# A change to a kernel

A Trainium2 kernel in raw Bass. Each change is traced through the code before it is run; then its result is given, and at the end why.

## The inputs

The reference program's inputs, by name, type and shape:

~~~text
x: float32 [8, 128, 512]
ctx_4096: float32 [8, 128, 512]
mask_BxSxS2_ff1: float32 [8, 128, 128]
L0_attn_Wq: float32 [512, 512]
L0_attn_bq: float32 [512]
L0_attn_Wk: float32 [512, 512]
L0_attn_bk: float32 [512]
L0_attn_Wv: float32 [512, 512]
L0_attn_bv: float32 [512]
L0_attn_Wo: float32 [512, 512]
L0_attn_bo: float32 [512]
L0_xattn_wq: float32 [512, 4096]
L0_xattn_wk: float32 [512, 1024]
L0_xattn_wv: float32 [512, 1024]
L0_xattn_wo: float32 [4096, 512]
L0_ffn_gate_qweight: int32 [64, 1376]
L0_ffn_gate_scales: float16 [4, 1376]
L0_ffn_gate_zeros: int32 [4, 172]
L0_ffn_up_qweight: int32 [64, 1376]
L0_ffn_up_scales: float16 [4, 1376]
L0_ffn_up_zeros: int32 [4, 172]
L0_ffn_down_qweight: int32 [172, 512]
L0_ffn_down_scales: float16 [11, 512]
L0_ffn_down_zeros: int32 [11, 64]
~~~

## The kernel

This version passes the check below. Parts that the changes do not touch are left out, as marked.

~~~python
from contextlib import ExitStack
import numpy as np
import concourse.bass as bass
from concourse import mybir
ALU = mybir.AluOpType
ACT = mybir.ActivationFunctionType
AX_X = mybir.AxisListType.X
F32 = mybir.dt.float32
F16 = mybir.dt.float16
BF16 = mybir.dt.bfloat16
I32 = mybir.dt.int32
P = 128
NB, S, D = 8, 128, 512
T = NB * S
NK = D // P
HALF = 512
NHALF = T // HALF
BH = HALF // S
H1, HD1 = 32, 16
HC = P // HD1
G, QH, DK = 8, 4, 128
INTER, GS, PACK = 1376, 128, 8
NI = -(-INTER // P)
IPAD = NI * P
EPS = 1e-5
E_X = 6
E_W = 8
E_QK = 6
E_V1 = 6
E_P = 8
E_Q2 = 9
E_V2 = 7
E_I = 3
NEG = -(2.0 ** 100)
def decoder_kernel(nc, x, xT, ctxT, mask, wqT, wkT, wvT, woT, bq, bk, bv, bo, xwq, xwk, xwv, xwo,
                   gq, gs, gz, uq, us, uz, dq, ds, dz, ident_d, tri_d, hmask_d, cosq_d, sinq_d, cosk_d,
                   sink_d, shq_d, shz_d, out):
    with ExitStack() as ctx:
        def sem(name):
            return ctx.enter_context(nc.semaphore(name))
        def sb(name, shape, dt, stack=ctx):
            return stack.enter_context(nc.sbuf_tensor(name, shape, dt))
        bank = [ctx.enter_context(nc.psum_tensor(f"bank{i}", [P, 512], F32)) for i in range(8)]
        res = sb("res", [P, NB, D], F32)
        aTh = sb("aTh", [P, NK, T], F16)
        aTl = sb("aTl", [P, NK, T], F16)
# ... lines 47 to 62 left out
        sinq = sb("sinq", [P, S], F32)
        cosk = sb("cosk", [P, S], F32)
        sink = sb("sink", [P, S], F32)
        shq = sb("shq", [P, 1], I32)
        shz = sb("shz", [P, PACK], I32)
        lnst = sb("lnst", [P, 2, 6], F32)
        lnmv = sb("lnmv", [P, 2, 2], F32)
        lnsd = sb("lnsd", [P, 2, 2], F32)
        s1 = ExitStack()
# ... lines 72 to 123 left out
        s3 = ExitStack()
        wdh = sb("wdh", [P, NI, D], F16, s3)
        wdl = sb("wdl", [P, NI, D], F16, s3)
        inh = sb("inh", [P, NI, T], F16, s3)
        inl = sb("inl", [P, NI, T], F16, s3)
        qst = sb("qst", [P, 3, 512], I32, s3)
        sst = sb("sst", [P, 3, 512], F16, s3)
        zst = sb("zst", [P, 3, 512 // PACK], I32, s3)
        nib = sb("nib", [P, 512], I32, s3)
        znb = sb("znb", [P, 512], I32, s3)
        dif = sb("dif", [P, 512], F32, s3)
        deq = sb("deq", [P, 3, 512], F32, s3)
        wgh = sb("wgh", [P, 2, 512], F16, s3)
        wgl = sb("wgl", [P, 2, 512], F16, s3)
        sig = sb("sig", [P, NHALF, HALF], F32, s3)
        gated = sb("gated", [P, NHALF, HALF], F32, s3)
        yh = sb("yh", [P, 2, D], F16, s3)
        s3.close()
        const_in, act_in, w1_in, wo1_in = sem("const_in"), sem("act_in"), sem("w1_in"), sem("wo1_in")
        xT_hi, xT_lo, cT_hi, cT_lo = sem("xT_hi"), sem("xT_lo"), sem("cT_hi"), sem("cT_lo")
        consts_ready, res_ready = sem("consts_ready"), sem("res_ready")
        scaled_bias, bias_now, wo1_hi, wo1_ready = sem("scaled_bias"), sem("bias_now"), sem("wo1_hi"), sem("wo1_ready")
        w1_hi, w1_lo = sem("w1_hi"), sem("w1_lo")
        k1_psum, q1_psum, v1_psum = sem("k1_psum"), sem("q1_psum"), sem("v1_psum")
# ... lines 148 to 155 left out
        xt_psum, xt_hi, xt_lo = sem("xt_psum"), sem("xt_hi"), sem("xt_lo")
# ... lines 157 to 160 left out
        c_s, c_nmax, c_ebias, c_exp = sem("c_s"), sem("c_nmax"), sem("c_ebias"), sem("c_exp")
        c_rden, c_pnrm, c_t, c_pT_hi, c_pT_lo = sem("c_rden"), sem("c_pnrm"), sem("c_t"), sem("c_pT_hi"), sem("c_pT_lo")
        c_pv, c_o_hi, c_o_lo, c_wo, c_acc = sem("c_pv"), sem("c_o_hi"), sem("c_o_lo"), sem("c_wo"), sem("c_acc")
        f_in, f_nib, f_zsh, f_znb, f_dif, f_deq = sem("f_in"), sem("f_nib"), sem("f_zsh"), sem("f_znb"), sem("f_dif"), sem("f_deq")
        f_whi, f_wlo, f_dhi, f_dlo = sem("f_whi"), sem("f_wlo"), sem("f_dhi"), sem("f_dlo")
        f_gate, f_up, f_sig, f_gated, f_inter, f_ihi, f_ilo = (
            sem("f_gate"), sem("f_up"), sem("f_sig"), sem("f_gated"), sem("f_inter"), sem("f_ihi"), sem("f_ilo"))
        f_y, f_y16, out_done = sem("f_y"), sem("f_y16"), sem("out_done")
        NCONST = 16
        UB = 2 * BH
        UC = NHALF * UB
        TILES = NHALF * (1 + QH)
        def split_products(pe, out_ap, ah, al, bh, bl, first, last):
            pe.matmul(out_ap, ah, bh, start=first, stop=False)
            pe.matmul(out_ap, ah, bl, start=False, stop=False)
            return pe.matmul(out_ap, al, bh, start=False, stop=last)
        block = ctx.enter_context(nc.Block())
        @block.sync
        def _(sp):
            sp.dma_start(stT[:, :, :], xT.rearrange("(k p) t -> p k t", p=P)).then_inc(act_in, 16)
            consts = [(ident, ident_d), (tri_f, tri_d), (hmask, hmask_d), (cosq, cosq_d), (sinq, sinq_d),
                      (cosk, cosk_d), (sink, sink_d), (shq, shq_d), (shz, shz_d)]
            with nc.allow_non_contiguous_dma("bias columns"):
                for dst, src in consts:
                    sp.dma_start(dst[:, :], src).then_inc(const_in, 16)
                for i, src in enumerate((bq, bk, bv)):
                    sp.dma_start(bcol[:, i, :], src.rearrange("(c p) -> p c", p=P)).then_inc(const_in, 16)
                sp.dma_start(bo_bc[:, :], bo.partition_broadcast(P)).then_inc(const_in, 16)
                sp.dma_start(mask_f[:, :, :], mask.rearrange("b q k -> q b k")).then_inc(const_in, 16)
                sp.dma_start(res[:, :, :], x.rearrange("b t d -> t b d")).then_inc(const_in, 16)
                sp.dma_start(woTs[:, :, :], woT.rearrange("(k p) n -> p k n", p=P)).then_inc(const_in, 16)
            with sp.Fori(0, NK) as c:
                sp.wait_ge(w1_lo, c * 3)
                for i, w in enumerate((wqT, wkT, wvT)):
                    sp.dma_start(w1s[:, i, :, :],
                                 w.rearrange("(k p) n -> p k n", p=P)[:, :, bass.ds(c * P, P)]).then_inc(w1_in, 16)
            sp.wait_ge(xT_lo, NK)
            sp.dma_start(stT[:, :, :], ctxT.rearrange("(k p) t -> p k t", p=P)).then_inc(act_in, 16)
            sp.wait_ge(xt_lo, NB)
            with sp.Fori(0, G) as g:
                sp.wait_ge(x2_lo, g * 4)
                sp.dma_start(xks[:, :, :], xwk.rearrange("(k p) n -> p k n", p=P)[:, :, bass.ds(g * DK, DK)]).then_inc(x2_in, 16)
                sp.dma_start(xqs[:, :, :], xwq.rearrange("(k p) n -> p k n", p=P)[:, :, bass.ds(g * QH * DK, QH * DK)]).then_inc(x2_in, 16)
                sp.dma_start(xvs[:, :, :], xwv.rearrange("(k p) n -> p k n", p=P)[:, :, bass.ds(g * DK, DK)]).then_inc(x2_in, 16)
                sp.dma_start(xos[:, :, :], xwo.rearrange("(h p) n -> p h n", p=P)[:, bass.ds(g * QH, QH), :]).then_inc(x2_in, 16)
            sp.wait_ge(xt_lo, 2 * NB)
            with sp.Fori(0, NI) as i:
                sp.wait_ge(f_deq, i * 3)
                for m, (qw, sc, zw) in enumerate(((gq, gs, gz), (uq, us, uz), (dq, ds, dz))):
                    sp.dma_start(qst[:, m, :], qw[i]).then_inc(f_in, 16)
                    sp.dma_start(sst[:, m, :], sc[i].partition_broadcast(P)).then_inc(f_in, 16)
                    sp.dma_start(zst[:, m, :], zw[i].partition_broadcast(P)).then_inc(f_in, 16)
            for b in range(NB):
                sp.wait_ge(ln_out, 2 * NB + b + 1)
                sp.dma_start(out[b], res[:, b, :]).then_inc(out_done, 16)
            sp.wait_ge(out_done, 16 * NB)
        @block.gpsimd
        def _(pool):
            pool.wait_ge(const_in, 16 * NCONST)
            nc.gpsimd.tensor_copy(identb[:, :], ident[:, :]).then_inc(consts_ready, 1)
            nc.gpsimd.tensor_copy(tri[:, :], tri_f[:, :]).then_inc(consts_ready, 1)
            for b in range(NB):
                nc.gpsimd.tensor_tensor(res[:, b, :], res[:, b, :], bo_bc[:, :], ALU.add).then_inc(res_ready, 1)
            def by_batch(table):
                return table[:, :].unsqueeze(1).to_broadcast([P, BH, S])
            def as_batches(tile):
                return tile.rearrange("p (b t) -> p b t", b=BH)
            with pool.Fori(0, G) as g:
                def rotate(n, table):
                    i = n % 2
                    pool.wait_ge(tile_raw, g * TILES + n + 1)
                    nc.gpsimd.tensor_tensor(as_batches(rcos[:, i, :]), as_batches(rawt[:, i, :]), by_batch(table),
                                            ALU.mult).then_inc(tile_cos, 1)
                    pool.wait_ge(tile_cos, g * TILES + n + 1)
                    pool.wait_ge(tile_sin, g * TILES + n + 1)
                    nc.gpsimd.tensor_tensor(rcos[:, i, :], rcos[:, i, :], rsin[:, i, :], ALU.add).then_inc(tile_rot, 1)
                for half in range(NHALF):
                    for n in range(1 + QH):
                        rotate(half * (1 + QH) + n, cosk if n == 0 else cosq)
        @block.scalar
        def _(act):
            def split_hi(dst, src, e):
                return nc.scalar.activation(dst, src, ACT.Copy, scale=2.0 ** e)
# ... lines 244 to 271 left out
                    def base(n):
                        return c * UC + half * UB + n
# ... lines 274 to 292 left out
            def layer_norm_tail(first, stage):
                for b in range(NB):
                    act.wait_ge(ln_mv, first + b + 1)
                    nc.scalar.activation(lnsd[:, b % 2, 0:1], lnmv[:, b % 2, 1:2], ACT.Sqrt).then_inc(ln_sd, 1)
                    if stage:
                        act.wait_ge(xt_psum, first + b + 1)
                        split_hi(aTh[:, :, b * S:(b + 1) * S], bank[2 + b % 2][:, :].rearrange("p (k t) -> p k t", k=NK),
                                 E_X).then_inc(xt_hi, 1)
# ... lines 301 to 304 left out
            with act.Fori(0, G) as g:
# ... lines 306 to 315 left out
                def attend(u):
                    def exps(n):
                        act.wait_ge(c_ebias, g * NB + n + 1)
                        if n >= 2:
                            act.wait_ge(c_pnrm, g * NB + n - 1)
                        for j in range(QH):
                            last = nc.scalar.activation(prob[:, n % 2, j * S:(j + 1) * S],
                                                        bank[2 + n % 2][:, j * S:(j + 1) * S], ACT.Exp,
                                                        bias=ebias[:, n % 2, j:j + 1], scale=2.0 ** (-E_QK - E_Q2),
                                                        accum_out=den2[:, n % 2, j:j + 1])
                        last.then_inc(c_exp, 1)
                    def p_hi(n):
                        act.wait_ge(c_t, g * NB + n + 1)
                        if n >= 2:
                            act.wait_ge(c_pv, g * NB + n - 1)
                        split_hi(pTh[:, n % 2, :], bank[4][:, :], E_P).then_inc(c_pT_hi, 1)
                    def o_hi(n):
                        act.wait_ge(c_pv, g * NB + n + 1)
                        if n >= 2:
                            act.wait_ge(c_wo, g * NB + n - 1)
                        split_hi(o2h[:, n % 2, :, :], bank[5][:, :].rearrange("p (h t) -> p h t", h=QH),
                                 E_V2 - E_P - E_V2).then_inc(c_o_hi, 1)
                    if u < NB:
                        exps(u)
                    if 1 <= u <= NB:
                        p_hi(u - 1)
                    if 2 <= u <= NB + 1:
                        o_hi(u - 2)
                for half in range(NHALF):
# ... lines 345 to 347 left out
                    split_hi(v2h[:, half * BH:(half + 1) * BH, :], bank[6 + half][:, :].rearrange("p (b d) -> p b d", b=BH),
                             E_V2 - E_X - E_W).then_inc(v2_hi, 1)
                for u in range(NB + 2):
                    attend(u)
            layer_norm_tail(NB, True)
            with act.Fori(0, NI) as i:
                for m in range(2):
                    act.wait_ge(f_deq, i * 3 + m + 1)
                    act.wait_ge(f_up if m else f_gate, i * NHALF)
                    split_hi(wgh[:, m, :], deq[:, m, :], E_W).then_inc(f_whi, 1)
                for half in range(NHALF):
                    act.wait_ge(f_gate, i * NHALF + half + 1)
                    act.wait_ge(f_gated, i * NHALF + half)
                    nc.scalar.activation(sig[:, half, :], bank[2 * half][:, :], ACT.Sigmoid,
                                         scale=2.0 ** (-E_X - E_W)).then_inc(f_sig, 1)
            layer_norm_tail(2 * NB, False)
        @block.vector
        def _(dve):
            def split_lo(dst, src, hi, e):
                return nc.vector.scalar_tensor_tensor(out=dst, in0=src, scalar=2.0 ** e, in1=hi,
                                                      op0=ALU.mult, op1=ALU.subtract)
            nc.vector.memset(v1h[:, :, :, HD1:HD1 + 1], 1.0).then_inc(consts_ready, 1)
            for k in range(NK):
                dve.wait_ge(xT_hi, k + 1)
                split_lo(aTl[:, k, :], stT[:, k, :], aTh[:, k, :], E_X).then_inc(xT_lo, 1)
            dve.wait_ge(const_in, 16 * NCONST)
            nc.vector.tensor_scalar(mbias[:, :, :], mask_f[:, :, :], 0.0, NEG, ALU.is_equal,
                                    ALU.mult).then_inc(consts_ready, 1)
            for k in range(NK):
                dve.wait_ge(wo1_hi, k + 1)
                split_lo(woTl[:, k, :], woTs[:, k, :], woTh[:, k, :], E_W).then_inc(wo1_ready, 1)
            dve.wait_ge(scaled_bias, 3)
            with dve.Fori(0, NK) as c:
# ... lines 381 to 388 left out
                for half in range(NHALF):
# ... lines 390 to 407 left out
                    def base(n):
                        return c * UC + half * UB + n
# ... lines 410 to 434 left out
                    for n in range(UB + 2):
# ... lines 436 to 439 left out
                        if n >= 3 and n % 2 == 1:
                            normalise((n - 3) // 2)
                    dve.wait_ge(oT_psum, n1 * BH)
                    nc.vector.tensor_scalar(oTh[:, bass.ds(c, 1), half * HALF:(half + 1) * HALF],
                                            bank[6][:, :].unsqueeze(1), bnow[:, 2:3], None, ALU.add).then_inc(oT_hi, 1)
                    dve.wait_ge(oT_hi, n1)
                    nc.vector.scalar_tensor_tensor(
                        out=oTl[:, bass.ds(c, 1), half * HALF:(half + 1) * HALF], in0=bank[6][:, :].unsqueeze(1),
                        scalar=bnow[:, 2:3], in1=oTh[:, bass.ds(c, 1), half * HALF:(half + 1) * HALF],
                        op0=ALU.add, op1=ALU.subtract).then_inc(oT_lo, 1)
            for k in range(NK):
                dve.wait_ge(cT_hi, k + 1)
                split_lo(cTl[:, k, :], stT[:, k, :], cTh[:, k, :], E_X).then_inc(cT_lo, 1)
            def layer_norm(first, add_psum, stage):
                for b in range(NB):
                    i = b % 2
                    r = res[:, b, :]
                    done = first + b + 1
                    if add_psum:
                        add_psum(b)
                    nc.vector.bn_stats(lnst[:, i, :], r).then_inc(ln_stat, 1)
                    dve.wait_ge(ln_stat, done)
                    nc.vector.bn_aggr(lnmv[:, i, :], lnst[:, i, :]).then_inc(ln_rs, 1)
                    dve.wait_ge(ln_rs, 3 * (done - 1) + 1)
                    nc.vector.tensor_scalar(lnmv[:, i, 1:2], lnmv[:, i, 1:2], EPS, None, ALU.add).then_inc(ln_mv, 1)
                    dve.wait_ge(ln_sd, done)
                    nc.vector.reciprocal(lnsd[:, i, 1:2], lnsd[:, i, 0:1]).then_inc(ln_rs, 1)
                    dve.wait_ge(ln_rs, 3 * (done - 1) + 2)
                    dve.wait_ge(ln_mv, done)
                    nc.vector.tensor_scalar(r, r, lnmv[:, i, 0:1], lnsd[:, i, 1:2], ALU.subtract,
                                            ALU.mult).then_inc(ln_out, 1)
                    dve.wait_ge(ln_out, done)
                    nc.vector.tensor_copy(lnst[:, i, 0:1], lnsd[:, i, 1:2]).then_inc(ln_rs, 1)
                    dve.wait_ge(ln_rs, 3 * done)
                    if stage:
                        dve.wait_ge(xt_hi, done)
                        split_lo(aTl[:, :, b * S:(b + 1) * S], bank[2 + i][:, :].rearrange("p (k t) -> p k t", k=NK),
                                 aTh[:, :, b * S:(b + 1) * S], E_X).then_inc(xt_lo, 1)
            def add_self(b):
                dve.wait_ge(y_psum, b + 1)
                dve.wait_ge(res_ready, b + 1)
                nc.vector.scalar_tensor_tensor(out=res[:, b, :], in0=bank[b % 2][:, :], scalar=2.0 ** (-E_V1 - E_W),
                                               in1=res[:, b, :], op0=ALU.mult, op1=ALU.add).then_inc(ln_sum, 1)
                dve.wait_ge(ln_sum, b + 1)
            layer_norm(0, add_self, True)
# ... lines 485 to 542 left out
                def add_out(n):
                    dve.wait_ge(c_wo, g * NB + n + 1)
                    nc.vector.scalar_tensor_tensor(out=res[:, n, :], in0=bank[6 + n % 2][:, :], scalar=2.0 ** (-E_V2 - E_W),
                                                   in1=res[:, n, :], op0=ALU.mult, op1=ALU.add).then_inc(c_acc, 1)
# ... lines 547 to 554 left out
                    if n >= 3:
                        add_out(n - 3)
            dve.wait_ge(c_acc, G * NB)
            layer_norm(NB, None, True)
            with dve.Fori(0, NI) as i:
                for m in range(3):
                    done = i * 3 + m
                    if m == 0:
                        dve.wait_ge(f_in, (i + 1) * 144)
                    nc.vector.tensor_scalar(nib[:, :], qst[:, m, :], shq[:, 0:1], 15, ALU.logical_shift_right,
                                            ALU.bitwise_and).then_inc(f_nib, 1)
                    nc.vector.tensor_tensor(znb[:, :].rearrange("p (w j) -> p w j", j=PACK),
                                            zst[:, m, :].unsqueeze(2).to_broadcast([P, 512 // PACK, PACK]),
                                            shz[:, :].unsqueeze(1).to_broadcast([P, 512 // PACK, PACK]),
                                            ALU.logical_shift_right).then_inc(f_zsh, 1)
                    dve.wait_ge(f_zsh, done + 1)
                    nc.vector.tensor_scalar(znb[:, :], znb[:, :], 15, None, ALU.bitwise_and).then_inc(f_znb, 1)
                    dve.wait_ge(f_nib, done + 1)
                    dve.wait_ge(f_znb, done + 1)
                    nc.vector.tensor_tensor(dif[:, :], nib[:, :], znb[:, :], ALU.subtract).then_inc(f_dif, 1)
                    dve.wait_ge(f_dif, done + 1)
                    dve.wait_ge(f_wlo if m < 2 else f_dlo, (i * 2 + m) if m < 2 else i)
                    nc.vector.scalar_tensor_tensor(out=deq[:, m, :], in0=dif[:, :], scalar=-1.0, in1=sst[:, m, :],
                                                   op0=ALU.add, op1=ALU.mult).then_inc(f_deq, 1)
                    dve.wait_ge(f_deq, done + 1)
                    if m < 2:
                        dve.wait_ge(f_whi, i * 2 + m + 1)
                        split_lo(wgl[:, m, :], deq[:, m, :], wgh[:, m, :], E_W).then_inc(f_wlo, 1)
                    else:
                        nc.vector.tensor_scalar(wdh[:, bass.ds(i, 1), :], deq[:, 2, :].unsqueeze(1), 2.0 ** E_W, None,
                                                ALU.mult).then_inc(f_dhi, 1)
                        dve.wait_ge(f_dhi, i + 1)
                        split_lo(wdl[:, bass.ds(i, 1), :], deq[:, 2, :].unsqueeze(1), wdh[:, bass.ds(i, 1), :],
                                 E_W).then_inc(f_dlo, 1)
                for half in range(NHALF):
                    n = i * NHALF + half
                    dve.wait_ge(f_sig, n + 1)
                    dve.wait_ge(f_ilo, n)
                    nc.vector.tensor_tensor(gated[:, half, :], bank[2 * half][:, :], sig[:, half, :],
                                            ALU.mult).then_inc(f_gated, 1)
                    dve.wait_ge(f_gated, n + 1)
                    dve.wait_ge(f_up, n + 1)
                    nc.vector.scalar_tensor_tensor(out=gated[:, half, :], in0=bank[2 * half + 1][:, :],
                                                   scalar=2.0 ** (E_I - 2 * E_X - 2 * E_W), in1=gated[:, half, :],
                                                   op0=ALU.mult, op1=ALU.mult).then_inc(f_inter, 1)
                    dve.wait_ge(f_inter, n + 1)
                    nc.vector.tensor_scalar(inh[:, bass.ds(i, 1), half * HALF:(half + 1) * HALF],
                                            gated[:, half, :].unsqueeze(1), 1.0, None, ALU.mult).then_inc(f_ihi, 1)
                    dve.wait_ge(f_ihi, n + 1)
                    nc.vector.tensor_tensor(inl[:, bass.ds(i, 1), half * HALF:(half + 1) * HALF],
                                            gated[:, half, :].unsqueeze(1),
                                            inh[:, bass.ds(i, 1), half * HALF:(half + 1) * HALF],
                                            ALU.subtract).then_inc(f_ilo, 1)
            def add_ffn(b):
                dve.wait_ge(f_y, b + 1)
                nc.vector.tensor_scalar(yh[:, b % 2, :], bank[4 + b % 2][:, :], 2.0 ** (-E_I - E_W), None,
                                        ALU.mult).then_inc(f_y16, 1)
                dve.wait_ge(f_y16, b + 1)
                nc.vector.tensor_tensor(res[:, b, :], res[:, b, :], yh[:, b % 2, :], ALU.add).then_inc(ln_sum, 1)
                dve.wait_ge(ln_sum, NB + b + 1)
            layer_norm(2 * NB, add_ffn, False)
        @block.tensor
        def _(pe):
# ... lines 618 to 620 left out
            def project(dst, wh, wl, xh, xl, cols):
                for k in range(NK):
                    last = split_products(pe_, dst, wh[k], wl[k], xh[:, k, cols], xl[:, k, cols], k == 0, k == NK - 1)
                return last
# ... lines 625 to 644 left out
                    def base(n):
                        return c * UC + half * UB + n
# ... lines 647 to 693 left out
            def turn_stream(first, b):
                pe.wait_ge(ln_out, first + b + 1)
                if b >= 2:
                    pe.wait_ge(xt_lo, first + b - 1)
                for k in range(NK):
                    last = pe_.transpose(bank[2 + b % 2][:, k * P:(k + 1) * P], res[:, b, k * P:(k + 1) * P], ident[:, :])
                last.then_inc(xt_psum, 1)
# ... lines 701 to 763 left out
                def merge(n):
                    pe.wait_ge(c_o_lo, g * NB + n + 1)
                    if n >= 2:
                        pe.wait_ge(c_acc, g * NB + n - 1)
                    for h in range(QH):
                        last = split_products(pe_, bank[6 + n % 2][:, :], o2h[:, n % 2, h, :], o2l[:, n % 2, h, :],
                                              xoh[:, h, :], xol[:, h, :], h == 0, h == QH - 1)
                    last.then_inc(c_wo, 1)
# ... lines 772 to 779 left out
                        merge(n - 3)
            for b in range(NB):
                turn_stream(NB, b)
            pe.wait_ge(xt_lo, 2 * NB)
            with pe.Fori(0, NI) as i:
                for half in range(NHALF):
                    cols = slice(half * HALF, (half + 1) * HALF)
                    for m, done in ((0, f_gate), (1, f_up)):
                        if half == 0:
                            pe.wait_ge(f_wlo, i * 2 + m + 1)
                        pe.wait_ge(f_inter, i * NHALF + half)
                        project(bank[2 * half + m][:, :], [wgh[:, m, k * P:(k + 1) * P] for k in range(NK)],
                                [wgl[:, m, k * P:(k + 1) * P] for k in range(NK)], aTh, aTl, cols).then_inc(done, 1)
            pe.wait_ge(f_ilo, NI * NHALF)
            pe.wait_ge(f_dlo, NI)
            for b in range(NB):
                if b >= 2:
                    pe.wait_ge(f_y16, b - 1)
                for k in range(NI):
                    last = split_products(pe_, bank[4 + b % 2][:, :], inh[:, k, b * S:(b + 1) * S], inl[:, k, b * S:(b + 1) * S],
                                          wdh[:, k, :], wdl[:, k, :], k == 0, k == NI - 1)
                last.then_inc(f_y, 1)
def constants():
    ar = np.arange
    inv = (1.0 / np.float32(10000.0) ** (ar(0, DK, 2, dtype=np.float32) / np.float32(DK))).astype(np.float32)
    ang = (ar(S, dtype=np.float32)[None, :] * inv[:, None]).astype(np.float32)
    cos, sin = np.cos(ang).astype(np.float32), np.sin(ang).astype(np.float32)
    cos = np.concatenate([cos, cos], 0)
    sin = np.concatenate([sin, -sin], 0)
    root = np.float32(1.0 / np.sqrt(DK))
    part = ar(P)
    return {
        "ident": np.eye(P, dtype=np.float32),
        "tri": np.where(part[None, :] > part[:, None], np.float32(NEG), np.float32(0)).astype(np.float32),
        "hmask": (part[:, None] // HD1 == ar(HC)[None, :]).astype(np.float32),
        "cosq": cos * root, "sinq": sin * root, "cosk": cos, "sink": sin,
        "shq": (4 * (part % PACK)).astype(np.int32)[:, None],
        "shz": np.tile((4 * ar(PACK)).astype(np.int32)[None, :], (P, 1)),
    }
def layout(inputs):
    a = {k: np.asarray(v) for k, v in inputs.items()}
    r = {
        "x": a["x"], "xT": a["x"].reshape(T, D).T, "ctxT": a["ctx_4096"].reshape(T, D).T,
        "mask": a["mask_BxSxS2_ff1"],
        "wqT": a["L0_attn_Wq"].T, "wkT": a["L0_attn_Wk"].T, "wvT": a["L0_attn_Wv"].T, "woT": a["L0_attn_Wo"].T,
        "bq": a["L0_attn_bq"], "bk": a["L0_attn_bk"], "bv": a["L0_attn_bv"], "bo": a["L0_attn_bo"],
        "xwq": a["L0_xattn_wq"], "xwk": a["L0_xattn_wk"], "xwv": a["L0_xattn_wv"], "xwo": a["L0_xattn_wo"],
    }
    def rows(q):
        return np.repeat(q, PACK, axis=0)
    for s, name in (("g", "gate"), ("u", "up")):
        q, sc, z = (a[f"L0_ffn_{name}_{w}"] for w in ("qweight", "scales", "zeros"))
        q = np.pad(rows(q), ((0, 0), (0, IPAD - INTER)))
        sc = np.pad(sc, ((0, 0), (0, IPAD - INTER)))
        z = np.pad(z, ((0, 0), (0, (IPAD - INTER) // PACK)))
        r[s + "q"] = q.reshape(NK, P, NI, P).transpose(2, 1, 0, 3).reshape(NI, P, NK * P)
        r[s + "s"] = sc.reshape(NK, NI, P).transpose(1, 0, 2).reshape(NI, NK * P)
        r[s + "z"] = z.reshape(NK, NI, P // PACK).transpose(1, 0, 2).reshape(NI, NK * P // PACK)
    q = np.pad(rows(a["L0_ffn_down_qweight"]), ((0, IPAD - INTER), (0, 0)))
    r["dq"] = q.reshape(NI, P, D)
    r["ds"], r["dz"] = a["L0_ffn_down_scales"], a["L0_ffn_down_zeros"]
    return r
_ARGS = ["x", "xT", "ctxT", "mask", "wqT", "wkT", "wvT", "woT", "bq", "bk", "bv", "bo", "xwq", "xwk", "xwv", "xwo",
         "gq", "gs", "gz", "uq", "us", "uz", "dq", "ds", "dz",
         "ident", "tri", "hmask", "cosq", "sinq", "cosk", "sink", "shq", "shz"]
def kernel(**inputs):
    import concourse.bacc as bacc
    from concourse.bass_utils import run_bass_kernel_spmd
    nc = bacc.Bacc("TRN2", target_bir_lowering=False, num_devices=1)
    data = {**layout(inputs), **constants()}
    arrays, args = {}, []
    for name in _ARGS:
        arrays[f"in_{name}"] = np.ascontiguousarray(data[name])
        args.append(nc.dram_tensor(f"in_{name}", arrays[f"in_{name}"].shape,
                                   mybir.dt.from_np(arrays[f"in_{name}"].dtype), kind="ExternalInput").ap())
    out = nc.dram_tensor("out", (NB, S, D), F32, kind="ExternalOutput").ap()
    decoder_kernel(nc, *args, out)
    return run_bass_kernel_spmd(nc, [arrays], core_ids=[0]).results[0]["out"]
~~~

## The check

Each version is built for the chip and then run in the instruction-level simulator with its race detector on. The run must end, and the outputs must be finite and agree with the reference within bounds. A version can fail by a data race, a semaphore race, a deadlock, NaN or inf, wrong values, a read of memory that it has not written, or a refusal by the build. The simulator fills memory that was never written with NaN and refuses most reads of bytes that still belong to an earlier tile. The race detector takes semaphore waits and drains, with what follows from them, as order. Queue order serves between TensorE's matmuls and transposes, except in the row-tile case below; on another engine it does not order a compute instruction's write after an earlier compute instruction's read, whatever the distance. It also counts as data races, when nothing orders them, two engines on one PSUM bank and 32-partition quadrant, reads included; two matmuls from different row tiles of one tiling mode into one bank and quadrant; and two Pool instructions in which different Q7 cores both read or both write the same 16 partitions, the cores being counted from each operand's start partition. A wait on an engine's compute instruction covers its earlier compute instructions. Most reads of SBUF or PSUM bytes last written under another tensor's name are refused, padding included.

## Change 1, to the kernel above

~~~diff
--- before.py
+++ after.py
@@ -9,6 +9,7 @@
 F16 = mybir.dt.float16
 BF16 = mybir.dt.bfloat16
 I32 = mybir.dt.int32
+U16 = mybir.dt.uint16
 P = 128
 NB, S, D = 8, 128, 512
 T = NB * S
@@ -21,6 +22,7 @@
 G, QH, DK = 8, 4, 128
 INTER, GS, PACK = 1376, 128, 8
 NI = -(-INTER // P)
+NR = 3 * NI
 IPAD = NI * P
 EPS = 1e-5
 E_X = 6
@@ -32,8 +34,9 @@
 E_V2 = 7
 E_I = 3
 NEG = -(2.0 ** 100)
+SIX_BITS = 0xFFE0
 def decoder_kernel(nc, x, xT, ctxT, mask, wqT, wkT, wvT, woT, bq, bk, bv, bo, xwq, xwk, xwv, xwo,
-                   gq, gs, gz, uq, us, uz, dq, ds, dz, ident_d, tri_d, hmask_d, cosq_d, sinq_d, cosk_d,
+                   fq, fs, fz, scratch, ident_d, tri_d, hmask_d, cosq_d, sinq_d, cosk_d,
                    sink_d, shq_d, shz_d, out):
     with ExitStack() as ctx:
         def sem(name):
@@ -63,8 +66,21 @@
         sinq = sb("sinq", [P, S], F32)
         cosk = sb("cosk", [P, S], F32)
         sink = sb("sink", [P, S], F32)
-        shq = sb("shq", [P, 1], I32)
+        shq = sb("shq", [P, 1], U16)
         shz = sb("shz", [P, PACK], I32)
+        tz = sb("tz", [NR, D // PACK], I32)
+        ts = sb("ts", [NR, D], F16)
+        znb = sb("znb", [NR, D], I32)
+        z1 = sb("z1", [NR, D], F16)
+        sw = sb("sw", [NR, D], F16)
+        sa = sb("sa", [NR, D], F16)
+        sl = sb("sl", [NR, D], F16)
+        qst = sb("qst", [P, 2, 3 * D], U16)
+        tst = sb("tst", [P, 2, 3, 3 * D], F16)
+        nib = sb("nib", [P, 3 * D], U16)
+        dif = sb("dif", [P, 3 * D], F16)
+        wgh = sb("wgh", [P, 2, 2, D], F16)
+        wgl = sb("wgl", [P, 2, 2, D], F16)
         lnst = sb("lnst", [P, 2, 6], F32)
         lnmv = sb("lnmv", [P, 2, 2], F32)
         lnsd = sb("lnsd", [P, 2, 2], F32)
@@ -126,21 +142,13 @@
         wdl = sb("wdl", [P, NI, D], F16, s3)
         inh = sb("inh", [P, NI, T], F16, s3)
         inl = sb("inl", [P, NI, T], F16, s3)
-        qst = sb("qst", [P, 3, 512], I32, s3)
-        sst = sb("sst", [P, 3, 512], F16, s3)
-        zst = sb("zst", [P, 3, 512 // PACK], I32, s3)
-        nib = sb("nib", [P, 512], I32, s3)
-        znb = sb("znb", [P, 512], I32, s3)
-        dif = sb("dif", [P, 512], F32, s3)
-        deq = sb("deq", [P, 3, 512], F32, s3)
-        wgh = sb("wgh", [P, 2, 512], F16, s3)
-        wgl = sb("wgl", [P, 2, 512], F16, s3)
         sig = sb("sig", [P, NHALF, HALF], F32, s3)
         gated = sb("gated", [P, NHALF, HALF], F32, s3)
         yh = sb("yh", [P, 2, D], F16, s3)
         s3.close()
         const_in, act_in, w1_in, wo1_in = sem("const_in"), sem("act_in"), sem("w1_in"), sem("wo1_in")
         xT_hi, xT_lo, cT_hi, cT_lo = sem("xT_hi"), sem("xT_lo"), sem("cT_hi"), sem("cT_lo")
+        shz_in = sem("shz_in")
         consts_ready, res_ready = sem("consts_ready"), sem("res_ready")
         scaled_bias, bias_now, wo1_hi, wo1_ready = sem("scaled_bias"), sem("bias_now"), sem("wo1_hi"), sem("wo1_ready")
         w1_hi, w1_lo = sem("w1_hi"), sem("w1_lo")
@@ -161,12 +169,12 @@
         c_s, c_nmax, c_ebias, c_exp = sem("c_s"), sem("c_nmax"), sem("c_ebias"), sem("c_exp")
         c_rden, c_pnrm, c_t, c_pT_hi, c_pT_lo = sem("c_rden"), sem("c_pnrm"), sem("c_t"), sem("c_pT_hi"), sem("c_pT_lo")
         c_pv, c_o_hi, c_o_lo, c_wo, c_acc = sem("c_pv"), sem("c_o_hi"), sem("c_o_lo"), sem("c_wo"), sem("c_acc")
-        f_in, f_nib, f_zsh, f_znb, f_dif, f_deq = sem("f_in"), sem("f_nib"), sem("f_zsh"), sem("f_znb"), sem("f_dif"), sem("f_deq")
-        f_whi, f_wlo, f_dhi, f_dlo = sem("f_whi"), sem("f_wlo"), sem("f_dhi"), sem("f_dlo")
+        tab_in, tab_step, tab_ready, tab_out = sem("tab_in"), sem("tab_step"), sem("tab_ready"), sem("tab_out")
+        codes_in, f_nib, f_dif, f_wlo, f_dlo = [sem("codes_in0"), sem("codes_in1")], sem("f_nib"), sem("f_dif"), sem("f_wlo"), sem("f_dlo")
         f_gate, f_up, f_sig, f_gated, f_inter, f_ihi, f_ilo = (
             sem("f_gate"), sem("f_up"), sem("f_sig"), sem("f_gated"), sem("f_inter"), sem("f_ihi"), sem("f_ilo"))
         f_y, f_y16, out_done = sem("f_y"), sem("f_y16"), sem("out_done")
-        NCONST = 16
+        NCONST = 15
         UB = 2 * BH
         UC = NHALF * UB
         TILES = NHALF * (1 + QH)
@@ -177,9 +185,12 @@
         block = ctx.enter_context(nc.Block())
         @block.sync
         def _(sp):
+            sp.dma_start(shz[:, :], shz_d).then_inc(shz_in, 16)
+            sp.dma_start(tz[:, :], fz).then_inc(tab_in, 16)
+            sp.dma_start(ts[:, :], fs).then_inc(tab_in, 16)
             sp.dma_start(stT[:, :, :], xT.rearrange("(k p) t -> p k t", p=P)).then_inc(act_in, 16)
             consts = [(ident, ident_d), (tri_f, tri_d), (hmask, hmask_d), (cosq, cosq_d), (sinq, sinq_d),
-                      (cosk, cosk_d), (sink, sink_d), (shq, shq_d), (shz, shz_d)]
+                      (cosk, cosk_d), (sink, sink_d), (shq, shq_d)]
             with nc.allow_non_contiguous_dma("bias columns"):
                 for dst, src in consts:
                     sp.dma_start(dst[:, :], src).then_inc(const_in, 16)
@@ -194,6 +205,9 @@
                 for i, w in enumerate((wqT, wkT, wvT)):
                     sp.dma_start(w1s[:, i, :, :],
                                  w.rearrange("(k p) n -> p k n", p=P)[:, :, bass.ds(c * P, P)]).then_inc(w1_in, 16)
+            sp.wait_ge(tab_ready, 3)
+            for t, src in enumerate((z1, sa, sl)):
+                sp.dma_start(scratch[t], src[:, :]).then_inc(tab_out, 16)
             sp.wait_ge(xT_lo, NK)
             sp.dma_start(stT[:, :, :], ctxT.rearrange("(k p) t -> p k t", p=P)).then_inc(act_in, 16)
             sp.wait_ge(xt_lo, NB)
@@ -203,13 +217,17 @@
                 sp.dma_start(xqs[:, :, :], xwq.rearrange("(k p) n -> p k n", p=P)[:, :, bass.ds(g * QH * DK, QH * DK)]).then_inc(x2_in, 16)
                 sp.dma_start(xvs[:, :, :], xwv.rearrange("(k p) n -> p k n", p=P)[:, :, bass.ds(g * DK, DK)]).then_inc(x2_in, 16)
                 sp.dma_start(xos[:, :, :], xwo.rearrange("(h p) n -> p h n", p=P)[:, bass.ds(g * QH, QH), :]).then_inc(x2_in, 16)
-            sp.wait_ge(xt_lo, 2 * NB)
-            with sp.Fori(0, NI) as i:
-                sp.wait_ge(f_deq, i * 3)
-                for m, (qw, sc, zw) in enumerate(((gq, gs, gz), (uq, us, uz), (dq, ds, dz))):
-                    sp.dma_start(qst[:, m, :], qw[i]).then_inc(f_in, 16)
-                    sp.dma_start(sst[:, m, :], sc[i].partition_broadcast(P)).then_inc(f_in, 16)
-                    sp.dma_start(zst[:, m, :], zw[i].partition_broadcast(P)).then_inc(f_in, 16)
+            def load_codes(i):
+                if i >= 2:
+                    sp.wait_ge(f_wlo, i - 1)
+                    sp.wait_ge(f_dlo, i - 1)
+                sp.dma_start(qst[:, i % 2, :].rearrange("p (m n) -> p m n", m=3),
+                             fq[i].rearrange("m p n -> p m n")).then_inc(codes_in[i % 2], 16)
+                sp.dma_start(tst[:, i % 2, :, :],
+                             scratch[:, 3 * i:3 * i + 3, :].rearrange("t m n -> t (m n)").partition_broadcast(P)).then_inc(codes_in[i % 2], 16)
+            sp.wait_ge(tab_out, 48)
+            for i in range(NI):
+                load_codes(i)
             for b in range(NB):
                 sp.wait_ge(ln_out, 2 * NB + b + 1)
                 sp.dma_start(out[b], res[:, b, :]).then_inc(out_done, 16)
@@ -350,16 +368,21 @@
                 for u in range(NB + 2):
                     attend(u)
             layer_norm_tail(NB, True)
-            with act.Fori(0, NI) as i:
-                for m in range(2):
-                    act.wait_ge(f_deq, i * 3 + m + 1)
-                    act.wait_ge(f_up if m else f_gate, i * NHALF)
-                    split_hi(wgh[:, m, :], deq[:, m, :], E_W).then_inc(f_whi, 1)
+            def gate_sigmoid(i, half):
+                n = i * NHALF + half
+                act.wait_ge(f_gate, n + 1)
+                if i >= 1:
+                    act.wait_ge(f_gated, n - 1)
+                nc.scalar.activation(sig[:, half, :], bank[2 * half][:, :], ACT.Sigmoid,
+                                     scale=2.0 ** (-E_X - E_W)).then_inc(f_sig, 1)
+            def inter_hi(i, half):
+                act.wait_ge(f_inter, i * NHALF + half + 1)
+                nc.scalar.activation(inh[:, i, half * HALF:(half + 1) * HALF], gated[:, half, :],
+                                     ACT.Copy).then_inc(f_ihi, 1)
+            for i in range(NI):
                 for half in range(NHALF):
-                    act.wait_ge(f_gate, i * NHALF + half + 1)
-                    act.wait_ge(f_gated, i * NHALF + half)
-                    nc.scalar.activation(sig[:, half, :], bank[2 * half][:, :], ACT.Sigmoid,
-                                         scale=2.0 ** (-E_X - E_W)).then_inc(f_sig, 1)
+                    gate_sigmoid(i, half)
+                    inter_hi(i, half)
             layer_norm_tail(2 * NB, False)
         @block.vector
         def _(dve):
@@ -367,6 +390,23 @@
                 return nc.vector.scalar_tensor_tensor(out=dst, in0=src, scalar=2.0 ** e, in1=hi,
                                                       op0=ALU.mult, op1=ALU.subtract)
             nc.vector.memset(v1h[:, :, :, HD1:HD1 + 1], 1.0).then_inc(consts_ready, 1)
+            def tables():
+                dve.wait_ge(shz_in, 16)
+                dve.wait_ge(tab_in, 32)
+                nc.vector.tensor_tensor(znb[:, :].rearrange("r (w j) -> r w j", j=PACK),
+                                        tz[:, :].unsqueeze(2).to_broadcast([NR, D // PACK, PACK]),
+                                        shz[0:NR, :].unsqueeze(1).to_broadcast([NR, D // PACK, PACK]),
+                                        ALU.logical_shift_right).then_inc(tab_step, 1)
+                nc.vector.tensor_scalar(sw[:, :], ts[:, :], 2.0 ** E_W, None, ALU.mult).then_inc(tab_step, 1)
+                dve.wait_ge(tab_step, 2)
+                nc.vector.tensor_scalar(znb[:, :], znb[:, :], 15, None, ALU.bitwise_and).then_inc(tab_step, 1)
+                nc.vector.tensor_scalar(sa[:, :].bitcast(U16), sw[:, :].bitcast(U16), SIX_BITS, None,
+                                        ALU.bitwise_and).then_inc(tab_ready, 1)
+                dve.wait_ge(tab_step, 3)
+                nc.vector.tensor_scalar(z1[:, :], znb[:, :], 1.0, None, ALU.add).then_inc(tab_ready, 1)
+                dve.wait_ge(tab_ready, 2)
+                nc.vector.tensor_tensor(sl[:, :], sw[:, :], sa[:, :], ALU.subtract).then_inc(tab_ready, 1)
+            tables()
             for k in range(NK):
                 dve.wait_ge(xT_hi, k + 1)
                 split_lo(aTl[:, k, :], stT[:, k, :], aTh[:, k, :], E_X).then_inc(xT_lo, 1)
@@ -450,7 +490,7 @@
             for k in range(NK):
                 dve.wait_ge(cT_hi, k + 1)
                 split_lo(cTl[:, k, :], stT[:, k, :], cTh[:, k, :], E_X).then_inc(cT_lo, 1)
-            def layer_norm(first, add_psum, stage):
+            def layer_norm(first, add_psum, stage, between=None):
                 for b in range(NB):
                     i = b % 2
                     r = res[:, b, :]
@@ -475,6 +515,8 @@
                         dve.wait_ge(xt_hi, done)
                         split_lo(aTl[:, :, b * S:(b + 1) * S], bank[2 + i][:, :].rearrange("p (k t) -> p k t", k=NK),
                                  aTh[:, :, b * S:(b + 1) * S], E_X).then_inc(xt_lo, 1)
+                    if between:
+                        between(b)
             def add_self(b):
                 dve.wait_ge(y_psum, b + 1)
                 dve.wait_ge(res_ready, b + 1)
@@ -555,56 +597,61 @@
                     if n >= 3:
                         add_out(n - 3)
             dve.wait_ge(c_acc, G * NB)
-            layer_norm(NB, None, True)
-            with dve.Fori(0, NI) as i:
-                for m in range(3):
-                    done = i * 3 + m
-                    if m == 0:
-                        dve.wait_ge(f_in, (i + 1) * 144)
-                    nc.vector.tensor_scalar(nib[:, :], qst[:, m, :], shq[:, 0:1], 15, ALU.logical_shift_right,
-                                            ALU.bitwise_and).then_inc(f_nib, 1)
-                    nc.vector.tensor_tensor(znb[:, :].rearrange("p (w j) -> p w j", j=PACK),
-                                            zst[:, m, :].unsqueeze(2).to_broadcast([P, 512 // PACK, PACK]),
-                                            shz[:, :].unsqueeze(1).to_broadcast([P, 512 // PACK, PACK]),
-                                            ALU.logical_shift_right).then_inc(f_zsh, 1)
-                    dve.wait_ge(f_zsh, done + 1)
-                    nc.vector.tensor_scalar(znb[:, :], znb[:, :], 15, None, ALU.bitwise_and).then_inc(f_znb, 1)
-                    dve.wait_ge(f_nib, done + 1)
-                    dve.wait_ge(f_znb, done + 1)
-                    nc.vector.tensor_tensor(dif[:, :], nib[:, :], znb[:, :], ALU.subtract).then_inc(f_dif, 1)
-                    dve.wait_ge(f_dif, done + 1)
-                    dve.wait_ge(f_wlo if m < 2 else f_dlo, (i * 2 + m) if m < 2 else i)
-                    nc.vector.scalar_tensor_tensor(out=deq[:, m, :], in0=dif[:, :], scalar=-1.0, in1=sst[:, m, :],
-                                                   op0=ALU.add, op1=ALU.mult).then_inc(f_deq, 1)
-                    dve.wait_ge(f_deq, done + 1)
-                    if m < 2:
-                        dve.wait_ge(f_whi, i * 2 + m + 1)
-                        split_lo(wgl[:, m, :], deq[:, m, :], wgh[:, m, :], E_W).then_inc(f_wlo, 1)
-                    else:
-                        nc.vector.tensor_scalar(wdh[:, bass.ds(i, 1), :], deq[:, 2, :].unsqueeze(1), 2.0 ** E_W, None,
-                                                ALU.mult).then_inc(f_dhi, 1)
-                        dve.wait_ge(f_dhi, i + 1)
-                        split_lo(wdl[:, bass.ds(i, 1), :], deq[:, 2, :].unsqueeze(1), wdh[:, bass.ds(i, 1), :],
-                                 E_W).then_inc(f_dlo, 1)
-                for half in range(NHALF):
-                    n = i * NHALF + half
-                    dve.wait_ge(f_sig, n + 1)
-                    dve.wait_ge(f_ilo, n)
-                    nc.vector.tensor_tensor(gated[:, half, :], bank[2 * half][:, :], sig[:, half, :],
-                                            ALU.mult).then_inc(f_gated, 1)
-                    dve.wait_ge(f_gated, n + 1)
-                    dve.wait_ge(f_up, n + 1)
-                    nc.vector.scalar_tensor_tensor(out=gated[:, half, :], in0=bank[2 * half + 1][:, :],
-                                                   scalar=2.0 ** (E_I - 2 * E_X - 2 * E_W), in1=gated[:, half, :],
-                                                   op0=ALU.mult, op1=ALU.mult).then_inc(f_inter, 1)
-                    dve.wait_ge(f_inter, n + 1)
-                    nc.vector.tensor_scalar(inh[:, bass.ds(i, 1), half * HALF:(half + 1) * HALF],
-                                            gated[:, half, :].unsqueeze(1), 1.0, None, ALU.mult).then_inc(f_ihi, 1)
-                    dve.wait_ge(f_ihi, n + 1)
-                    nc.vector.tensor_tensor(inl[:, bass.ds(i, 1), half * HALF:(half + 1) * HALF],
-                                            gated[:, half, :].unsqueeze(1),
-                                            inh[:, bass.ds(i, 1), half * HALF:(half + 1) * HALF],
-                                            ALU.subtract).then_inc(f_ilo, 1)
+            def codes(i):
+                dve.wait_ge(codes_in[i % 2], 32 * (i // 2 + 1))
+                nc.vector.tensor_scalar(nib[:, :], qst[:, i % 2, :], shq[:, 0:1], 15, ALU.logical_shift_right,
+                                        ALU.bitwise_and).then_inc(f_nib, 1)
+                dve.wait_ge(f_nib, i + 1)
+                if i >= 1:
+                    dve.wait_ge(f_dlo, i)
+                nc.vector.tensor_tensor(dif[:, :], nib[:, :], tst[:, i % 2, 0, :], ALU.subtract).then_inc(f_dif, 1)
+                dve.wait_ge(f_dif, i + 1)
+            def gate_up_weights(i):
+                if i >= 2:
+                    dve.wait_ge(f_up, (i - 1) * NHALF)
+                for t, dst in ((1, wgh), (2, wgl)):
+                    last = nc.vector.tensor_tensor(dst[:, i % 2, :, :].rearrange("p m n -> p (m n)"), dif[:, 0:2 * D],
+                                                   tst[:, i % 2, t, 0:2 * D], ALU.mult)
+                last.then_inc(f_wlo, 1)
+            def down_weights(i):
+                for t, dst in ((1, wdh), (2, wdl)):
+                    last = nc.vector.tensor_tensor(dst[:, i, :], dif[:, 2 * D:], tst[:, i % 2, t, 2 * D:], ALU.mult)
+                last.then_inc(f_dlo, 1)
+            def first_weights(b):
+                if b == 0:
+                    codes(0)
+                    gate_up_weights(0)
+            layer_norm(NB, None, True, first_weights)
+            down_weights(0)
+            def gate_times_up(i, half):
+                n = i * NHALF + half
+                dve.wait_ge(f_sig, n + 1)
+                if i >= 1:
+                    dve.wait_ge(f_ilo, n - 1)
+                nc.vector.tensor_tensor(gated[:, half, :], bank[2 * half][:, :], sig[:, half, :],
+                                        ALU.mult).then_inc(f_gated, 1)
+                dve.wait_ge(f_gated, n + 1)
+                dve.wait_ge(f_up, n + 1)
+                nc.vector.scalar_tensor_tensor(out=gated[:, half, :], in0=bank[2 * half + 1][:, :],
+                                               scalar=2.0 ** (E_I - 2 * E_X - 2 * E_W), in1=gated[:, half, :],
+                                               op0=ALU.mult, op1=ALU.mult).then_inc(f_inter, 1)
+            def inter_lo(i, half):
+                n = i * NHALF + half
+                dve.wait_ge(f_inter, n + 1)
+                dve.wait_ge(f_ihi, n + 1)
+                cols = slice(half * HALF, (half + 1) * HALF)
+                nc.vector.tensor_tensor(inl[:, i, cols], gated[:, half, :], inh[:, i, cols],
+                                        ALU.subtract).then_inc(f_ilo, 1)
+            for i in range(NI):
+                if i + 1 < NI:
+                    codes(i + 1)
+                    gate_up_weights(i + 1)
+                gate_times_up(i, 0)
+                inter_lo(i, 0)
+                if i + 1 < NI:
+                    down_weights(i + 1)
+                gate_times_up(i, 1)
+                inter_lo(i, 1)
             def add_ffn(b):
                 dve.wait_ge(f_y, b + 1)
                 nc.vector.tensor_scalar(yh[:, b % 2, :], bank[4 + b % 2][:, :], 2.0 ** (-E_I - E_W), None,
@@ -780,25 +827,29 @@
                         merge(n - 3)
             for b in range(NB):
                 turn_stream(NB, b)
-            pe.wait_ge(xt_lo, 2 * NB)
-            with pe.Fori(0, NI) as i:
-                for half in range(NHALF):
-                    cols = slice(half * HALF, (half + 1) * HALF)
-                    for m, done in ((0, f_gate), (1, f_up)):
-                        if half == 0:
-                            pe.wait_ge(f_wlo, i * 2 + m + 1)
-                        pe.wait_ge(f_inter, i * NHALF + half)
-                        project(bank[2 * half + m][:, :], [wgh[:, m, k * P:(k + 1) * P] for k in range(NK)],
-                                [wgl[:, m, k * P:(k + 1) * P] for k in range(NK)], aTh, aTl, cols).then_inc(done, 1)
-            pe.wait_ge(f_ilo, NI * NHALF)
-            pe.wait_ge(f_dlo, NI)
-            for b in range(NB):
+            def gate_up(i, half):
+                cols = slice(half * HALF, (half + 1) * HALF)
+                if i >= 1:
+                    pe.wait_ge(f_inter, (i - 1) * NHALF + half + 1)
+                for m, done in ((0, f_gate), (1, f_up)):
+                    project(bank[2 * half + m][:, :], [wgh[:, i % 2, m, k * P:(k + 1) * P] for k in range(NK)],
+                            [wgl[:, i % 2, m, k * P:(k + 1) * P] for k in range(NK)], aTh, aTl, cols).then_inc(done, 1)
+            def down(b):
+                pe.wait_ge(f_ilo, (NI - 1) * NHALF + b // BH + 1)
                 if b >= 2:
                     pe.wait_ge(f_y16, b - 1)
                 for k in range(NI):
                     last = split_products(pe_, bank[4 + b % 2][:, :], inh[:, k, b * S:(b + 1) * S], inl[:, k, b * S:(b + 1) * S],
                                           wdh[:, k, :], wdl[:, k, :], k == 0, k == NI - 1)
                 last.then_inc(f_y, 1)
+            pe.wait_ge(xt_lo, 2 * NB)
+            for i in range(NI):
+                pe.wait_ge(f_wlo, i + 1)
+                for half in range(NHALF):
+                    gate_up(i, half)
+            pe.wait_ge(f_dlo, NI)
+            for b in range(NB):
+                down(b)
 def constants():
     ar = np.arange
     inv = (1.0 / np.float32(10000.0) ** (ar(0, DK, 2, dtype=np.float32) / np.float32(DK))).astype(np.float32)
@@ -813,7 +864,7 @@
         "tri": np.where(part[None, :] > part[:, None], np.float32(NEG), np.float32(0)).astype(np.float32),
         "hmask": (part[:, None] // HD1 == ar(HC)[None, :]).astype(np.float32),
         "cosq": cos * root, "sinq": sin * root, "cosk": cos, "sink": sin,
-        "shq": (4 * (part % PACK)).astype(np.int32)[:, None],
+        "shq": (4 * (part % 4)).astype(np.uint16)[:, None],
         "shz": np.tile((4 * ar(PACK)).astype(np.int32)[None, :], (P, 1)),
     }
 def layout(inputs):
@@ -825,22 +876,28 @@
         "bq": a["L0_attn_bq"], "bk": a["L0_attn_bk"], "bv": a["L0_attn_bv"], "bo": a["L0_attn_bo"],
         "xwq": a["L0_xattn_wq"], "xwk": a["L0_xattn_wk"], "xwv": a["L0_xattn_wv"], "xwo": a["L0_xattn_wo"],
     }
-    def rows(q):
-        return np.repeat(q, PACK, axis=0)
-    for s, name in (("g", "gate"), ("u", "up")):
+    def codes(q):
+        halves = np.ascontiguousarray(q).view(np.uint16).reshape(q.shape[0], q.shape[1], 2)
+        return np.repeat(halves.transpose(0, 2, 1).reshape(2 * q.shape[0], q.shape[1]), 4, axis=0)
+    def wide(v, n):
+        return np.pad(v, ((0, 0), (0, n - v.shape[1])))
+    def k_tiles(v, n):
+        return wide(v, NI * n).reshape(NK, -1, NI, n).transpose(2, 1, 0, 3).reshape(NI, -1, NK * n)
+    fq, fs, fz = [], [], []
+    for name in ("gate", "up"):
         q, sc, z = (a[f"L0_ffn_{name}_{w}"] for w in ("qweight", "scales", "zeros"))
-        q = np.pad(rows(q), ((0, 0), (0, IPAD - INTER)))
-        sc = np.pad(sc, ((0, 0), (0, IPAD - INTER)))
-        z = np.pad(z, ((0, 0), (0, (IPAD - INTER) // PACK)))
-        r[s + "q"] = q.reshape(NK, P, NI, P).transpose(2, 1, 0, 3).reshape(NI, P, NK * P)
-        r[s + "s"] = sc.reshape(NK, NI, P).transpose(1, 0, 2).reshape(NI, NK * P)
-        r[s + "z"] = z.reshape(NK, NI, P // PACK).transpose(1, 0, 2).reshape(NI, NK * P // PACK)
-    q = np.pad(rows(a["L0_ffn_down_qweight"]), ((0, IPAD - INTER), (0, 0)))
-    r["dq"] = q.reshape(NI, P, D)
-    r["ds"], r["dz"] = a["L0_ffn_down_scales"], a["L0_ffn_down_zeros"]
+        fq.append(k_tiles(codes(q), P))
+        fs.append(k_tiles(sc, P)[:, 0])
+        fz.append(k_tiles(z, P // PACK)[:, 0])
+    q = np.pad(codes(a["L0_ffn_down_qweight"]), ((0, IPAD - INTER), (0, 0)))
+    fq.append(q.reshape(NI, P, D))
+    fs.append(a["L0_ffn_down_scales"])
+    fz.append(a["L0_ffn_down_zeros"])
+    r["fq"] = np.stack(fq, 1)
+    r["fs"], r["fz"] = np.stack(fs, 1).reshape(NR, D), np.stack(fz, 1).reshape(NR, D // PACK)
     return r
 _ARGS = ["x", "xT", "ctxT", "mask", "wqT", "wkT", "wvT", "woT", "bq", "bk", "bv", "bo", "xwq", "xwk", "xwv", "xwo",
-         "gq", "gs", "gz", "uq", "us", "uz", "dq", "ds", "dz",
+         "fq", "fs", "fz", "scratch",
          "ident", "tri", "hmask", "cosq", "sinq", "cosk", "sink", "shq", "shz"]
 def kernel(**inputs):
     import concourse.bacc as bacc
@@ -849,6 +906,9 @@
     data = {**layout(inputs), **constants()}
     arrays, args = {}, []
     for name in _ARGS:
+        if name == "scratch":
+            args.append(nc.dram_tensor("scratch", (3, NR, D), F16).ap())
+            continue
         arrays[f"in_{name}"] = np.ascontiguousarray(data[name])
         args.append(nc.dram_tensor(f"in_{name}", arrays[f"in_{name}"].shape,
                                    mybir.dt.from_np(arrays[f"in_{name}"].dtype), kind="ExternalInput").ap())
~~~

### Trace

1. The hunks, in order.
   - Names: `U16`, `NR = 33`, `SIX_BITS = 0xFFE0`. The nine weight arguments become `fq, fs, fz, scratch`.
   - Buffers: `shq` becomes U16. `tz, ts, znb, z1, sw, sa, sl` on 33 partitions, plus `qst, tst, nib, dif, wgh, wgl`, move to the permanent stack. The s3 copies and `sst, zst, deq` go.
   - Semaphores: `shz_in`, four `tab_*` and two `codes_in` are new. `f_in, f_zsh, f_znb, f_deq, f_whi, f_dhi` go. `NCONST` is 15.
   - Sync queue: early `shz, tz, ts`; three stores to `scratch`; `load_codes`.
   - ScalarE: `gate_sigmoid` and `inter_hi`, which now writes `inh`.
   - VectorE: `tables`, a `between` hook, `codes`, `gate_up_weights`, `down_weights`, `gate_times_up`, `inter_lo`.
   - TensorE: `gate_up` on two weight slots, and `down` with a per-half wait.
   - Host: 16-bit code halves, `shq = 4*(part % 4)`, stacked tables, an internal DRAM tensor.

2. Does `NCONST = 15` match? Eight constants, three biases, `bo`, `mask`, `res` and `woT` make 15 transfers. `shz` alone counts on `shz_in`, and `dve.wait_ge(shz_in, 16)` precedes its only use.

3. Are the tables ordered inside VectorE? `tab_in` reaches 32 only with both loads landed. The shift and `sw` raise `tab_step` to 2; the wait at 2 precedes the in-place AND and the `sa` operation. The AND makes 3, awaited before `z1`. `tab_ready` is 1 after `sa` and 2 after `z1`, awaited before `sl` reads `sa`. The stores wait for 3. All semaphore increments here come from one engine, so no other producer can satisfy them.

4. Is `scratch` read before it lands? The Trainium skill's DMA page states that transfers through one queue are not ordered and only the full semaphore count shows landing. `sp.wait_ge(tab_out, 48)` asks for all three stores before the first broadcast load. Each load reads rows 3i to 3i+2, and `(m n)` merges strides 512 and 1, giving 1536 contiguous elements. The shape [128, 3, 1536] equals `tst[:, i % 2, :, :]`. For i = 10 the rows are 30 to 32, inside 33.

5. Can `codes_in` be met by the wrong transfer? Load 0 puts 32 on `codes_in[0]`; `codes(0)` waits for 32. Load 2 waits `f_wlo >= 1` and `f_dlo >= 1`, both raised after that wait. `codes(2)` waits for 64, and `codes(10)` waits for 192, which is six loads. The same two waits cover reads of `qst` and `tst` slot 0, since a wait covers earlier VectorE instructions.

6. Do `nib` and `dif` get overwritten early? `codes(i)` ends with `dve.wait_ge(f_dif, i + 1)`, so `nib` has been read before the next shift. Before writing `dif`, `codes(1)` waits `f_dlo >= 1`; `down_weights(0)` is later than both gate products, so all readers of trip 0 are covered. `codes(10)` waits for 10, raised by `down_weights(9)` in trip 8.

7. Do the `wgh` slots survive? `gate_up_weights(2)` waits `f_up >= 2`, both halves of block 0; `gate_up_weights(10)` waits for 18, blocks 0 to 8. TensorE waits `f_wlo >= i + 1` before block i. The increment sits on the `wgl` write, which covers `wgh`.

8. Is there a cycle? The hook at b = 0 needs load 0, which needs `x2_lo` up to 28 and the scratch stores, all earlier work. In trip i VectorE needs load i+1, hence `f_dlo >= i`, given in trip i-2. It needs `f_up >= 2i`, block i-1, whose TensorE waits ask `f_inter` at most 2(i-2)+2, given in trip i-2. ScalarE alternates: sigmoid n raises `f_sig`, VectorE raises `f_inter`, then `inter_hi` n raises `f_ihi`, then `inter_lo`. No cycle forms; the last trip skips the i+1 calls.

9. Are PSUM banks shared at once? For half 0, ScalarE reads bank 0 after `f_gate`, and VectorE reads it only after `f_sig`. TensorE rewrites banks 0 and 1 for block i after `f_inter >= 2(i-1)+1`, past both reads. Half 1 does likewise on banks 2 and 3, and block 0 follows `xt_lo >= 16`, past the transposes' readers. `down` uses banks 4 and 5 with `f_y16`, so starting at `f_ilo >= 21` while half 1 runs touches no bank in use. Rows b = 0 to 3 need only half 0 columns; b = 4 asks for 22.

10. Are `sig`, `gated`, `inh` safe between engines? `gate_sigmoid` n waits `f_gated >= n - 1`, so product n-2 has read the slot. `gate_times_up` n waits `f_ilo >= n - 1`; `inter_lo` n-2 had waited for `f_ihi`, so ScalarE's read is also past. `inl` follows `f_ihi`, so the `down` wait on `f_ilo` covers `inh` too.

11. The s3 region reuses bytes of earlier stages. The first new s3 write on VectorE is `down_weights(0)`, after `c_acc` and the whole second norm; ScalarE's first writes follow `f_gate` or `f_inter`. The early writes (`qst, tst, nib, dif, wgh`) are now permanent, so the hook overlaps no attention buffer.

12. Are the codes right? Little-endian halves give low 16 bits first; row 8r+4h+j shifts by 4j and yields nibble 4h+j. Gate pads to 1408 columns, reshaped (4, 128, 11, 128); zeros pad to 176 words. `z1 = z + 1` replaces the old minus one.

13. Do the products stay exact? `dif` lies in -16 to 14. Clearing five bits leaves six significant bits in `sa`; six plus four is ten, within fp16's eleven. `sl` has at most five bits. So `wgh + wgl` equals 256 times the old value for ordinary scales.

14. Operand legality. Shift and AND run all-U16 with a U16 pointer scalar; the skill says a uint16 stream is zero-extended in raw-bit mode. The U16 view of fp16 is the same element size. The product operands are SBUF at partition 0, so start quadrants agree. Every scalar is a pointer of one dtype or an immediate. VectorE's instructions with a bank operand take one PSUM tensor.

15. Space: the permanent growth is 256 + 1024 + 2048 + 4096 + 6144 + 18432 + 6144 + 8192 = 46336 bytes per partition. The s1 and s2 allocations are left out, so the total cannot be formed; s3 itself loses buffers. This remains an open risk, not a finding.

16. No ordering or value fault appears. The riskiest new access is the broadcast read of `scratch`, closed by `sp.wait_ge(tab_out, 48)`; the slot reuse is closed by the `f_wlo` and `f_dlo` waits. The residual doubt is the permanent space and builder handling of the U16 immediates. The forecast is that the version passes.

Verdict before the run: it passes the check (chance of passing: 77 in 100).

### Result

The version passed the check.

## Why change 1 passed

A near version failed with a semaphore race:

~~~text
SemaphoreRace: DVE (I-1747) waits for semaphore $181 fq_in >= 32, which can be met by SP (I-122) (incremented it to 16), SP (I-123) (incremented it to 32) and also by SP (I-124) (incremented it to 48), SP (I-125) (incremented it to 64): on hardware the wait may pass after either.
~~~

From that version to this one:

~~~diff
--- before.py
+++ after.py
@@ -171,5 +171,5 @@
         c_pv, c_o_hi, c_o_lo, c_wo, c_acc = sem("c_pv"), sem("c_o_hi"), sem("c_o_lo"), sem("c_wo"), sem("c_acc")
         tab_in, tab_step, tab_ready, tab_out = sem("tab_in"), sem("tab_step"), sem("tab_ready"), sem("tab_out")
-        fq_in, f_nib, f_dif, f_wlo, f_dlo = sem("fq_in"), sem("f_nib"), sem("f_dif"), sem("f_wlo"), sem("f_dlo")
+        codes_in, f_nib, f_dif, f_wlo, f_dlo = [sem("codes_in0"), sem("codes_in1")], sem("f_nib"), sem("f_dif"), sem("f_wlo"), sem("f_dlo")
         f_gate, f_up, f_sig, f_gated, f_inter, f_ihi, f_ilo = (
             sem("f_gate"), sem("f_up"), sem("f_sig"), sem("f_gated"), sem("f_inter"), sem("f_ihi"), sem("f_ilo"))
@@ -223,7 +223,7 @@
                     sp.wait_ge(f_dlo, i - 1)
                 sp.dma_start(qst[:, i % 2, :].rearrange("p (m n) -> p m n", m=3),
-                             fq[i].rearrange("m p n -> p m n")).then_inc(fq_in, 16)
+                             fq[i].rearrange("m p n -> p m n")).then_inc(codes_in[i % 2], 16)
                 sp.dma_start(tst[:, i % 2, :, :],
-                             scratch[:, 3 * i:3 * i + 3, :].rearrange("t m n -> t (m n)").partition_broadcast(P)).then_inc(fq_in, 16)
+                             scratch[:, 3 * i:3 * i + 3, :].rearrange("t m n -> t (m n)").partition_broadcast(P)).then_inc(codes_in[i % 2], 16)
             sp.wait_ge(tab_out, 48)
             for i in range(NI):
@@ -599,5 +599,5 @@
             dve.wait_ge(c_acc, G * NB)
             def codes(i):
-                dve.wait_ge(fq_in, 32 * (i + 1))
+                dve.wait_ge(codes_in[i % 2], 32 * (i // 2 + 1))
                 nc.vector.tensor_scalar(nib[:, :], qst[:, i % 2, :], shq[:, 0:1], 15, ALU.logical_shift_right,
                                         ALU.bitwise_and).then_inc(f_nib, 1)
~~~

The riskiest place is the two-slot load of codes and tables. `load_codes(0)` and `load_codes(1)` issue with no wait between them, because `if i >= 2` skips both, so four transfers can be in flight together. Here each slot has its own semaphore: `then_inc(codes_in[i % 2], 16)` and `dve.wait_ge(codes_in[i % 2], 32 * (i // 2 + 1))`. For `codes(0)` only load 0 can bring `codes_in[0]` to 32. Load 2, the next on that semaphore, first waits `f_wlo` and `f_dlo` at 1, and VectorE raises both after its wait for 32.

The near version put all loads on `fq_in`. Its message says the wait for 32 can be met by I-122 and I-123 and also by I-124 and I-125, likely the pairs of loads 0 and 1. The Trainium skill's DMA page gives the rule: engines finish independently, so a later transfer's increments can fill an earlier one's count; one semaphore per in-flight slot.

Inside one slot both transfers must land for the sum of 32, so sharing is sound there. `scratch` is covered by `sp.wait_ge(tab_out, 48)`, which is the sum of all three stores.

On a chip. No chip run of this version is shown, and a pass in the simulator leaves that open.

The trace in hindsight. The forecast was right. Step 5 decided it: it recounts to 32 for load 0, 64 for load 2 and 192 for the sixth load of slot 0, and names the `f_wlo` and `f_dlo` waits that hold back load 2. It does not state that loads 0 and 1 are in flight together, which is the reason for two semaphores.

Step 3 is false in "All semaphore increments here come from one engine": `tab_in` is raised by two transfers of the sync queue. Its wait is sound because 32 needs both.

The result settles the space doubt of step 15, which rested on left-out allocations, and the builder doubt about U16 immediates in step 16. Step 11's account of reused bytes rests partly on left-out lines.

To carry over. When loads become double-buffered, list the transfers that can be in flight before the first guarded reload, and check that every increment a wait does not count is ordered after that wait or after the increments it counts.
